# A change to a kernel

A Trainium2 kernel in Tile. Each change is traced through the code before it is run; then its result is given, and at the end why.

## The inputs

From the reference program:

~~~python
kernel_name = 'mk_xattn_ffn_d2_seqx_r4_e4d80d'
~~~

The reference program's inputs, by name, type and shape:

~~~text
x: float32 [2, 1024, 256]
ctx_768: float32 [2, 77, 192]
mask_BxS2_bk0: bool [2, 77]
L0_xattn_Wq: float32 [256, 256]
L0_xattn_bq: float32 [256]
L0_xattn_Wk: float32 [192, 256]
L0_xattn_bk: float32 [256]
L0_xattn_Wv: float32 [192, 256]
L0_xattn_bv: float32 [256]
L0_xattn_Wo: float32 [256, 256]
L0_xattn_bo: float32 [256]
L0_ffn_W1: float32 [1024, 256]
L0_ffn_b1: float32 [1024]
L0_ffn_W2: float32 [256, 1024]
L0_ffn_b2: float32 [256]
L1_xattn_ln_x_g: float32 [192]
L1_xattn_ln_x_b: float32 [192]
L1_xattn_ln_l_g: float32 [256]
L1_xattn_ln_l_b: float32 [256]
L1_xattn_qn_g: float32 [64]
L1_xattn_kn_g: float32 [64]
L1_xattn_Wq: float32 [256, 256]
L1_xattn_Wkv: float32 [512, 192]
L1_xattn_Wlkv: float32 [512, 256]
L1_xattn_Wo: float32 [256, 256]
L1_xattn_bo: float32 [256]
L1_ffn_gate_w: float32 [8, 256]
L1_ffn_gate_b: float32 [8]
L1_ffn_w1: float32 [8, 256, 1024]
L1_ffn_b1: float32 [8, 1024]
L1_ffn_w3: float32 [8, 256, 1024]
L1_ffn_b3: float32 [8, 1024]
L1_ffn_w2: float32 [8, 512, 256]
L1_ffn_b2: float32 [8, 256]
L1_ffn_sw1: float32 [256, 1024]
L1_ffn_sb1: float32 [1024]
L1_ffn_sw3: float32 [256, 1024]
L1_ffn_sb3: float32 [1024]
L1_ffn_sw2: float32 [512, 256]
L1_ffn_sb2: float32 [256]
~~~

## The kernel

This version passes the check below. Parts that the changes do not touch are left out, as marked.

~~~python
from contextlib import ExitStack
import concourse.bass as bass
import concourse.tile as tile
from concourse import mybir
from concourse._compat import with_exitstack
from concourse.bass import ts
from concourse.masks import make_identity
FP = mybir.dt.float32
BF = mybir.dt.bfloat16
U8 = mybir.dt.uint8
U32 = mybir.dt.uint32
I32 = mybir.dt.int32
AF = mybir.ActivationFunctionType
ALU = mybir.AluOpType
AX = mybir.AxisListType
PSUM = bass.MemoryType.PSUM
P = 128
B, S, D = 2, 1024, 256
NT = B * S // P
TB = S // P
KV, DC = 77, 192
HC = DC // 2
H0 = 8
H1, DH1 = 4, 64
HID = 1024
NE, I = 8, 512
NX = NE + 1
IC = I // P
NK = S + KV
REG = B * S
NS = 2 * B * S // P + NE - 1
RT = NE * REG + NE * P
W = D + 1 + NE
LN_EPS = 1e-5
Q_EPS = 1e-5
RMS_EPS = 1e-8
QB = 127.0
ALPHA, LIMIT = 1.702, 7.0
MAGIC = 12582912.0
FLT_MAX = 3.4028234663852886e38
C_BQ, C_BK, C_LG, C_LB, C_XG, C_XB, C_QG, C_KG = 0, 2, 4, 6, 8, 10, 12, 13
C_B1 = 14
C_B3 = C_B1 + 8
C_BV = C_B3 + 8
C_N = C_BV + 2
R_BO, R_BV, R_B1, R_B2, R_LBO, R_GB = 0, 256, 512, 1536, 1792, 2048
R_QG = R_GB + NE
R_KG = R_QG + 64
R_N = R_KG + 64
@with_exitstack
def tile_kernel(ctx: ExitStack, tc: tile.TileContext, a, out):
    nc = tc.nc
    const = ctx.enter_context(tc.tile_pool(name="const", bufs=1))
    small = ctx.enter_context(tc.tile_pool(name="small", bufs=2))
    dram = ctx.enter_context(tc.tile_pool(name="dram", bufs=1, space=bass.MemoryType.DRAM))
    esr = ctx.enter_context(ExitStack())
    rpool = esr.enter_context(tc.tile_pool(name="rows", bufs=1))
    esw = ctx.enter_context(ExitStack())
    first1 = esw.enter_context(tc.tile_pool(name="p0w", bufs=1))
    def load(name, shape, src, eng=None, pool=None):
        t = (pool or first1).tile(shape, FP, name=name, tag=name)
        (eng or nc.sync).dma_start(t, src)
        return t
    def chunks(name, p):
        return a[name].rearrange("(c p) e -> p c e", p=p)
# ... lines 66 to 69 left out
    xs = const.tile([P, NT, D], FP, name="xs", tag="xs")
    x = [xs[:, t, :] for t in range(NT)]
    def load_tokens(g):
        nc.sync.dma_start(
            xs[:, 4 * g : 4 * g + 4, :], a["x"][ts(g, 4 * P), :].rearrange("(t p) d -> p t d", p=P)
        )
# ... lines 76 to 86 left out
    ident = const.tile([P, P], FP, name="ident", tag="ident")
    make_identity(nc, ident)
    ones = const.tile([P, P], FP, name="ones", tag="ones")
    nc.gpsimd.memset(ones, 1.0)
    eps = const.tile([P, 1], FP, name="eps", tag="eps")
    nc.gpsimd.memset(eps, LN_EPS)
    xd = dram.tile([RT, W], FP, name="xd")
    spare_i = const.tile([P, 1], I32, name="spare_i", tag="spare_i")
    nc.gpsimd.iota(spare_i, pattern=[[0, 1]], base=B * S, channel_multiplier=1)
    empty = const.tile([P, 1, W], FP, name="empty", tag="empty")
    nc.gpsimd.memset(empty, 0.0)
    nc.gpsimd.tensor_copy(empty[:, 0, D : D + 1], spare_i)
    def ln_stats(srcs, n, p=P):
        mv = small.tile([P, TB, 2], FP, name="mv", tag="mv")
        rstd = small.tile([P, TB], FP, name="rstd", tag="rstd")
        for i in range(n):
            st = small.tile([P, 6], FP, name="st", tag="st", bufs=4)
            nc.vector.bn_stats(st[:p], srcs[i])
            nc.vector.bn_aggr(mv[:p, i, :], st[:p])
        nc.scalar.activation(rstd[:p, :n], mv[:p, :n, 1], AF.Sqrt, bias=eps[:p])
        nc.vector.reciprocal(rstd[:p, :n], rstd[:p, :n])
        return mv, rstd
    def ln_apply(dst, src, mv, rstd, i, p=P):
        nc.vector.tensor_scalar(
            dst, src, mv[:p, i, 0:1], rstd[:p, i : i + 1], ALU.subtract, ALU.mult
        )
    with ExitStack() as es:
        one = es.enter_context(tc.tile_pool(name="p0c", bufs=1, reuse_waits="tile"))
        pool = es.enter_context(tc.tile_pool(name="p0", bufs=2, reuse_waits="tile"))
        ps_x = es.enter_context(tc.tile_pool(name="ps_x0", bufs=1, space=PSUM))
        ps_t = es.enter_context(tc.tile_pool(name="ps_t0", bufs=2, space=PSUM))
        ps_h = es.enter_context(tc.tile_pool(name="ps_h0", bufs=2, space=PSUM))
        ps_o = es.enter_context(tc.tile_pool(name="ps_o0", bufs=1, space=PSUM))
        magic = one.tile([P, 1], FP, name="magic")
        nc.gpsimd.memset(magic, MAGIC)
        nomagic = one.tile([P, 1], FP, name="nomagic")
        nc.gpsimd.memset(nomagic, -MAGIC)
        NC = B * KV
        kvT = {}
        v0 = one.tile([KV, B, D], FP, name="v0")
        mT = one.tile([P, 2, NC], FP, name="mT")
        qb = one.tile([KV, B], FP, name="qb")
        def context_side(name, w, at):
            kvT[name] = one.tile([P, 2, NC], FP, name=name)
            for ec in range(2):
                pk = ps_t.tile([P, 512], FP, name="pk", tag="t")
                for c in range(2):
                    nc.tensor.matmul(
                        pk[:, :NC], w[:, c, ts(ec, P)], ctxT[:, c, :], start=(c == 0), stop=(c == 1)
                    )
                nc.scalar.activation(
                    kvT[name][:, ec, :], pk[:, :NC], AF.Identity, bias=cols[:, at + ec : at + ec + 1]
                )
        def keys():
            context_side("kT0", wk, C_BK)
            kT = kvT["kT0"]
            for dc in range(2):
                pk = ps_t.tile([P, 512], FP, name="pm", tag="t")
# ... lines 145 to 149 left out
            pk = ps_x.tile([P, 512], FP, name="pqb", tag="x")
# ... lines 151 to 160 left out
        def values_folded():
            context_side("vT0", wv, C_BV)
            for b in range(B):
                pv = ps_o.tile([P, D], FP, name="pv", tag="o")
                for c in range(2):
                    nc.tensor.matmul(
                        pv[:KV], kvT["vT0"][:, c, ts(b, KV)], wo[:, c, :], start=(c == 0), stop=(c == 1)
                    )
                nc.vector.tensor_tensor(v0[:, b, :], pv[:KV], bo0, ALU.add)
        scale = float(1.0 / (D // H0) ** 0.5)
        G = NT // 4
        stats, xnTs, ps = {}, {}, {}
        def measured(g):
            stats[g] = ln_stats(x[4 * g : 4 * g + 4], 4)
        def turned_tokens(g):
            mv, rstd = stats.pop(g)
            xnT = pool.tile([P, 2, 512], FP, name="xnT")
            for pair in range(2):
                pt = ps_t.tile([P, 2, 2, P], FP, name="pt", tag="t")
                for k in range(2):
                    i = 2 * pair + k
                    y = pool.tile([P, D], FP, name="y0")
# ... lines 183 to 187 left out
        def softmax(g):
            b, xnT = g // 2, xnTs.pop(g)
            s2 = ps_h.tile([P, 2, 512], FP, name="s", tag="h")
# ... lines 191 to 194 left out
            sT = pool.tile([KV, 512], FP, name="sT")
# ... lines 196 to 199 left out
            nm = small.tile([P, 4], FP, name="nm0")
            nc.vector.tensor_reduce(nm, s, AX.X, ALU.max, negate=True)
            nc.vector.tensor_scalar_mul(nm, nm, scale)
            p = pool.tile([P, 4, KV], FP, name="p", bufs=3)
            den = small.tile([P, 4], FP, name="den", bufs=3)
# ... lines 205 to 215 left out
        mv1 = one.tile([P, NT, 2], FP, name="mv1")
        rstd1 = one.tile([P, NT], FP, name="rstd1")
        xn = one.tile([P, NT, D], FP, name="xn1")
        ax = one.tile([P, NT], FP, name="ax")
        qx = one.tile([P, NT], FP, name="qx")
        def output(g):
            b, (p, den) = g // 2, ps.pop(g)
            pp = ps_x.tile([P, 512], FP, name="pp", tag="x")
            for k in range(4):
                nc.tensor.transpose(pp[:KV, ts(k, P)], p[:, k, :], ident)
            pT = pool.tile([KV, 512], FP, name="pT")
            nc.scalar.copy(pT, pp[:KV])
            for k in range(4):
                t = 4 * g + k
                py = ps_o.tile([P, D], FP, name="py", tag="o")
                nc.tensor.matmul(py, pT[:, ts(k, P)], v0[:, b, :], start=True, stop=True)
                nc.vector.scalar_tensor_tensor(
                    x[t], py, den[:, k : k + 1], x[t], ALU.mult, ALU.add
                )
                st = small.tile([P, 6], FP, name="st", tag="st", bufs=4)
                nc.vector.bn_stats(st, x[t])
                nc.vector.bn_aggr(mv1[:, t, :], st)
                nc.vector.tensor_scalar(xn[:, t, :], x[t], mv1[:, t, 0:1], None, ALU.subtract)
            gs = slice(4 * g, 4 * g + 4)
            nc.vector.tensor_reduce(ax[:, gs], xn[:, gs, :], AX.X, ALU.max, apply_absolute_value=True)
        def magnitude(name, w, n, m):
            wt = one.tile([P, n, m], BF, name=f"{name}_b")
            tot = one.tile([P, 1], FP, name=f"{name}_tot")
            nc.scalar.activation(wt, w, AF.Abs, accum_out=tot)
            pw = ps_o.tile([P, D], FP, name="pw", tag="o")
            nc.tensor.matmul(pw[:, :1], ones, tot, start=True, stop=True)
            ws = one.tile([P, 1], FP, name=f"{name}_s")
            nc.vector.tensor_scalar(ws, pw[:, :1], 1.0 / (P * n * m), Q_EPS, ALU.mult, ALU.max)
            inv = one.tile([P, 1], FP, name=f"{name}_inv")
            nc.vector.reciprocal(inv, ws)
            return wt, ws, inv
        def ternary(w, wt, inv):
            nc.scalar.activation(w, w, AF.Identity, bias=magic, scale=inv)
            nc.vector.tensor_scalar(w, w, MAGIC + 1.0, MAGIC - 1.0, ALU.min, ALU.max)
            nc.scalar.activation(wt, w, AF.Identity, bias=nomagic)
        def pieces(dst, src, rem, n):
            for j in range(n):
                nc.vector.tensor_copy(dst(j), src)
                if j < n - 1:
                    nc.vector.tensor_tensor(rem, src, dst(j), ALU.subtract)
                    src = rem
        NJ = 3
        b9 = one.tile([NJ * NJ, HID], BF, name="b9")
        def bias_pieces():
            bp = one.tile([P, NJ, HID // P], BF, name="bp")
            brem = one.tile([P, HID // P], FP, name="brem")
            pieces(lambda j: bp[:, j, :], bcol, brem, NJ)
            bp_d = dram.tile([NJ, HID], BF, name="bp_d")
            nc.gpsimd.dma_start(bp_d.rearrange("j (p n) -> p j n", p=P), bp)
            for i in range(NJ):
                nc.gpsimd.dma_start(b9[NJ * i : NJ * i + NJ, :], bp_d)
        def scales(b):
            bs = slice(b * TB, (b + 1) * TB)
            am, q, rs = ax[:, bs], qx[:, bs], rstd1[:, bs]
            nc.scalar.activation(rs, mv1[:, bs, 1], AF.Sqrt, bias=eps)
            nc.vector.reciprocal(rs, rs)
            nc.vector.tensor_tensor(am, am, rs, ALU.mult)
            nc.vector.tensor_scalar(am, am, Q_EPS, 1.0 / QB, ALU.max, ALU.mult)
            nc.vector.reciprocal(q, am)
            nc.vector.tensor_tensor(q, q, rs, ALU.mult)
            nc.vector.tensor_scalar(am, am, ws1, None, ALU.mult)
            r = one.tile([P, TB], FP, name="r")
            nc.vector.reciprocal(r, am)
            r3 = one.tile([P, NJ, TB], BF, name="r3")
            pieces(lambda j: r3[:, j, :], r, r, NJ)
            r9 = one.tile([P, TB, NJ, NJ], FP, name="r9")
            for i in range(NJ):
                nc.vector.tensor_copy(
                    r9[:, :, i, :], r3[:, i, :].unsqueeze(2).to_broadcast([P, TB, NJ])
                )
            rT = one.tile([NJ * NJ, TB * P], BF, name="rT", bufs=2)
            for g in range(2):
                pr = ps_t.tile([P, 512], FP, name="pr", tag="t")
# ... lines 294 to 299 left out
        def first(t, rT):
            nc.gpsimd.tensor_tensor(x[t], x[t], rows[:, :D], ALU.add)
            xq = pool.tile([P, D], FP, name="xq")
            nc.vector.tensor_scalar(xq, xn[:, t, :], qx[:, t : t + 1], MAGIC, ALU.mult, ALU.add)
            pt = ps_x.tile([P, 512], FP, name="ptx", tag="x")
            for c in range(2):
                nc.tensor.transpose(pt[:, ts(c, P)], xq[:, ts(c, P)], ident)
            xqT = pool.tile([P, 2, P], BF, name="xqT")
# ... lines 308 to 310 left out
            ph = ps_h.tile([P, 2, 512], FP, name="ph", tag="h")
            for n in range(2):
                nc.tensor.matmul(
                    ph[:, n, :], rT[:, ts(t % TB, P)], b9[:, ts(n, 512)], start=True, stop=False
                )
                for c in range(2):
# ... lines 317 to 320 left out
        def middle(t, ph):
            h = pool.tile([P, HID], FP, name="h", bufs=3)
# ... lines 323 to 325 left out
            if t == 1:
                fill = nc.sync.dma_start(
                    xd.rearrange("(n p) w -> p n w", p=P), empty.to_broadcast([P, RT // P, W])
                )
                tc.add_manual_dep(
# ... lines 331 to 336 left out
        def requantised(h):
            ah = small.tile([P, 2], FP, name="ah", bufs=4)
            nc.vector.tensor_reduce(ah[:, 0:1], h, AX.X, ALU.max, apply_absolute_value=True)
            nc.vector.tensor_scalar(ah[:, 0:1], ah[:, 0:1], Q_EPS, 1.0 / QB, ALU.max, ALU.mult)
            nc.vector.reciprocal(ah[:, 1:2], ah[:, 0:1])
            nc.vector.tensor_scalar(ah[:, 0:1], ah[:, 0:1], ws2, None, ALU.mult)
            nc.scalar.activation(h, h, AF.Identity, bias=magic, scale=ah[:, 1:2])
            return h, ah
        def second(t, hq, ah):
            hqT = pool.tile([P, 8, P], BF, name="hqT")
            for half in range(2):
                pt = ps_t.tile([P, 4, P], FP, name="pth", tag="t")
# ... lines 349 to 355 left out
            py = ps_o.tile([P, D], FP, name="py1", tag="o")
# ... lines 357 to 366 left out
        w1, ws1, inv1 = magnitude("w1", wf[0], 2, HID)
        softmax(1)
        output(0)
        for g in (2, 3):
            measured(g)
        ternary(wf[0], w1, inv1)
        output(1)
        bias_pieces()
        w2, ws2, inv2 = magnitude("w2", wf[1], 8, D)
        turned_tokens(2)
        rTs = {0: scales(0)}
        softmax(2)
        ternary(wf[1], w2, inv2)
        turned_tokens(3)
        softmax(3)
        rest = {1: lambda: output(2), 3: lambda: output(3), 5: lambda: rTs.update({1: scales(1)})}
        phs, hs, qs2 = {}, {}, {}
        for n in range(NT + 3):
            if n < NT:
                phs[n] = first(n, rTs[n // TB])
            if 0 <= n - 1 < NT:
                hs[n - 1] = middle(n - 1, phs.pop(n - 1))
            if 0 <= n - 2 < NT:
                qs2[n - 2] = requantised(hs.pop(n - 2))
            if n >= 3:
                second(n - 3, *qs2.pop(n - 3))
            if n in rest:
                rest[n]()
    esw.close()
    ess = ctx.enter_context(ExitStack())
    shw = ess.enter_context(tc.tile_pool(name="p3w", bufs=1, reuse_waits="tile"))
    HS = S // 2
    G = 2
    QW = 512
    LOW = -1e30
    LIM = 36.0
    with ExitStack() as es:
        one = es.enter_context(tc.tile_pool(name="p2c", bufs=1, reuse_waits="tile"))
        ps_s = es.enter_context(tc.tile_pool(name="ps_s2", bufs=3, space=PSUM))
        ps_m = es.enter_context(tc.tile_pool(name="ps_m2", bufs=1, space=PSUM))
        ps_v = es.enter_context(tc.tile_pool(name="ps_v2", bufs=1, space=PSUM))
        def weight(name, p, m):
            t = one.tile([p, 2, m], FP, name=f"s_{name}")
            nc.sync.dma_start(t, a[name].rearrange("(c p) e -> p c e", p=p))
            return t
        ctx_sb = one.tile([KV, B, DC], FP, name="ctx_sb")
        nc.sync.dma_start(ctx_sb, a["ctx"].rearrange("b k d -> k b d"))
        wkv = weight("L1_xattn_WkvT", HC, 2 * D)
        wq1 = weight("L1_xattn_WqT", P, D)
        wlkv = weight("L1_xattn_WlkvT", P, 2 * D)
        wo1 = weight("L1_xattn_WoT", P, D)
        mask8 = one.tile([P, B * KV], U8, name="mask8")
        nc.gpsimd.dma_start(mask8, a["mask"].partition_broadcast(P))
        mask8c = one.tile([KV, B], U8, name="mask8c")
        nc.gpsimd.dma_start(mask8c, a["mask"].rearrange("(b k) -> k b", b=B))
        sw1 = shw.tile([P, 2, 2 * I], FP, name="sw1")
        nc.sync.dma_start(sw1, a["moe_s1"])
        sw3 = shw.tile([P, 2, 2 * I], FP, name="sw3")
        nc.sync.dma_start(sw3, a["moe_s3"])
        sw2 = shw.tile([P, 4, D], FP, name="sw2")
        nc.sync.dma_start(sw2, a["moe_s2"])
        gw = shw.tile([P, 2, NE], FP, name="gw")
        nc.sync.dma_start(gw, a["gate_wT"].rearrange("(c p) e -> p c e", p=P))
        maskb = one.tile([P, B, KV], FP, name="maskb")
        nc.vector.tensor_copy(maskb.rearrange("p b k -> p (b k)"), mask8)
        nc.vector.tensor_scalar(maskb, maskb, -1.0, -LOW, ALU.add, ALU.mult)
        maskc = one.tile([KV, B], FP, name="maskc")
        nc.vector.tensor_copy(maskc, mask8c)
        nc.vector.tensor_scalar(maskc, maskc, -1.0, -LOW, ALU.add, ALU.mult)
        qg = one.tile([P, 1], FP, name="qg")
        nc.vector.tensor_scalar_mul(qg, cols[:, C_QG : C_QG + 1], float(DH1**-0.5))
        kg = cols[:, C_KG : C_KG + 1]
        eps2 = one.tile([P, 1], FP, name="eps2")
        nc.gpsimd.memset(eps2, LN_EPS * LN_EPS)
        gains = one.tile([P, DH1], FP, name="gains")
        nc.vector.tensor_tensor(
            gains,
            rows[:, R_QG - R_B2 : R_QG - R_B2 + DH1],
            rows[:, R_KG - R_B2 : R_KG - R_B2 + DH1],
            ALU.mult,
        )
        nc.scalar.activation(gains, gains, AF.Abs, scale=float(DH1**-0.5))
        qT = [one.tile([P, H1, S], FP, name=f"qT1_{b}") for b in range(B)]
        kT = [one.tile([P, H1, HS], FP, name=f"kT1_{b}") for b in range(B)]
        kTc = [one.tile([P, 2, KV], FP, name=f"kTc_{b}") for b in range(B)]
        v = [one.tile([P, TB + 1, D], FP, name=f"v1_{b}") for b in range(B)]
        ssq = one.tile([P, NT, 2, 2, H1], FP, name="ssq")
        inv = one.tile([P, NT, 2, H1], FP, name="inv")
        cssq = one.tile([KV, B, 2, H1], FP, name="cssq")
        bound = one.tile([P, 1], FP, name="bound")
        boundc = one.tile([KV, B], FP, name="boundc")
        flag = one.tile([1, 1], I32, name="flag")
        rden_d = dram.tile([B * TB // G * 2, G, G * P], FP, name="rden_d")
        def rms_inverse(dst, ss):
            nc.scalar.activation(dst, ss, AF.Sqrt)
            nc.vector.tensor_scalar(dst, dst, float(DH1**-0.5), RMS_EPS, ALU.mult, ALU.max)
            nc.vector.reciprocal(dst, dst)
        esp = es.enter_context(ExitStack())
        prep = esp.enter_context(tc.tile_pool(name="p2p", bufs=2, reuse_waits="tile"))
        def context(b):
            cmv, crstd = ln_stats([ctx_sb[:, b, :]], 1, KV)
            cx = prep.tile([KV, DC], FP, name="cx")
            ln_apply(cx, ctx_sb[:, b, :], cmv, crstd, 0, KV)
            pc = ps_m.tile([P, 512], FP, name="pc", tag="m")
            cxT = prep.tile([HC, 2, KV], FP, name="cxT")
# ... lines 472 to 482 left out
            pkv = ps_v.tile([P, 512], FP, name="pkv", tag="v")
            for c in range(2):
                nc.tensor.matmul(pkv[:KV], cxT[:, c, :], wkv[:, c, :], start=(c == 0), stop=(c == 1))
            ck = prep.tile([KV, H1, DH1], FP, name="ck")
            nc.scalar.copy(ck.rearrange("p h d -> p (h d)"), pkv[:KV, :D])
            nc.vector.tensor_copy(v[b][:KV, TB, :], pkv[:KV, D:])
            csq = prep.tile([KV, 2, H1, DH1], FP, name="csq")
            nc.scalar.activation(csq[:, 0], ck, AF.Square)
            nc.gpsimd.tensor_tensor(
                csq[:, 1], csq[:, 0], gains[:KV].unsqueeze(1).to_broadcast([KV, H1, DH1]), ALU.mult
            )
            nc.vector.tensor_reduce(cssq[:, b], csq, AX.X, ALU.add)
            ci = small.tile([KV, H1], FP, name="ci")
            rms_inverse(ci, cssq[:, b, 0])
            nc.vector.tensor_tensor(ck, ck, ci.unsqueeze(2).to_broadcast([KV, H1, DH1]), ALU.mult)
            for _ in range(2):
                nc.vector.tensor_tensor(cssq[:, b, 1], cssq[:, b, 1], ci, ALU.mult)
            pck = ps_m.tile([P, 512], FP, name="pck", tag="m")
# ... lines 501 to 504 left out
            nc.vector.tensor_scalar(
                kTc[b].rearrange("p h k -> p (h k)"), pck[:, : 2 * KV], kg, None, ALU.mult
            )
        def latents(b):
            mv = small.tile([P, TB, 2], FP, name="mvl")
            r2 = small.tile([P, TB], FP, name="r2")
            for i in range(TB):
                st = small.tile([P, 6], FP, name="st", tag="st", bufs=4)
                nc.vector.bn_stats(st, x[b * TB + i])
                nc.vector.bn_aggr(mv[:, i, :], st)
            nc.scalar.activation(r2, mv[:, :, 1], AF.Sqrt, bias=eps2, scale=1.0 + LN_EPS)
            nc.vector.reciprocal(r2, r2)
            return mv, r2
        def normed_T(b, i, mv, r2):
            y = prep.tile([P, D], FP, name="y")
            ln_apply(y, x[b * TB + i], mv, r2, i)
            pt = ps_s.tile([P, 2, 512], FP, name="pt2", tag="s")
            for c in range(2):
                nc.tensor.transpose(pt[:, 0, ts(c, P)], y[:, ts(c, P)], ident)
            lnT = prep.tile([P, 2, P], FP, name="lnT")
# ... lines 525 to 533 left out
        def projected(b, i, lnT):
            pp = ps_s.tile([P, 2, 512], FP, name="pp2", tag="s")
# ... lines 536 to 539 left out
            qk = prep.tile([P, 2, H1, DH1], FP, name="qk", bufs=4)
            nc.scalar.copy(qk.rearrange("p n h d -> p n (h d)"), pp[:, :, :D])
            nc.vector.tensor_copy(v[b][:, i, :], pp[:, 1, D:])
            sq = prep.tile([P, 2, 2 * H1, DH1], FP, name="sq")
            nc.scalar.activation(sq[:, 0], qk.rearrange("p n h d -> p (n h) d"), AF.Square)
            nc.gpsimd.tensor_tensor(
                sq[:, 1], sq[:, 0], gains.unsqueeze(1).to_broadcast([P, 2 * H1, DH1]), ALU.mult
            )
            t = b * TB + i
# ... lines 549 to 553 left out
        def query_T(b, i, qk, kk):
            t = b * TB + i
            nc.gpsimd.tensor_tensor(
                kk[:, :, i % 4, i // 4, :],
                qk[:, 1],
                inv[:, t, 1].unsqueeze(2).to_broadcast([P, H1, DH1]),
                ALU.mult,
            )
            two = prep.tile([P, H1, 2, DH1], FP, name="two")
            nc.vector.tensor_tensor(
                two,
                qk[:, 0].unsqueeze(2).to_broadcast([P, H1, 2, DH1]),
                inv[:, t, 0].unsqueeze(2).unsqueeze(3).to_broadcast([P, H1, 2, DH1]),
                ALU.mult,
            )
            pt = ps_s.tile([P, 2, 512], FP, name="pt3", tag="s")
            for h in range(H1):
                nc.tensor.transpose(pt[:, 0, ts(h, P)], two[:, h].rearrange("p n d -> p (n d)"), ident)
            nc.scalar.activation(
                qT[b][:, :, ts(i, P)], pt[:, 0].rearrange("p (h t) -> p h t", h=H1), AF.Copy, scale=qg
            )
        def keys_T(b, h, kk):
            kh = kk[:, h]
            pt = ps_m.tile([P, 512], FP, name="pt4", tag="m")
            for i in range(4):
                nc.tensor.transpose(pt[:, ts(i, P)], kh[:, i].rearrange("p n d -> p (n d)"), ident)
            nc.vector.tensor_scalar(kT[b][:, h, :], pt, kg, None, ALU.mult)
        def bounded():
            w = prep.tile([P, NT, 2, H1], FP, name="w", bufs=1)
            nc.vector.tensor_tensor(w, ssq[:, :, 1], inv, ALU.mult)
            nc.vector.tensor_tensor(w, w, inv, ALU.mult)
            most = prep.tile([P, 2], FP, name="most", bufs=1)
            nc.vector.tensor_reduce(most, w.rearrange("p t n h -> p n t h"), AX.XY, ALU.max)
            mostc = prep.tile([KV, 1], FP, name="mostc", bufs=1)
            nc.vector.tensor_reduce(mostc, cssq[:, :, 1], AX.XY, ALU.max)
            nc.vector.tensor_tensor(most[:KV, 1:2], most[:KV, 1:2], mostc, ALU.max)
            pm = ps_m.tile([P, 512], FP, name="pmost", tag="m")
            for n in range(2):
                nc.tensor.matmul(pm[:1, ts(n, P)], most[:, n : n + 1], ident, start=True, stop=True)
            two = prep.tile([1, 4], FP, name="mosts", bufs=1)
            nc.vector.tensor_reduce(
                two[:, :2], pm[:1, : 2 * P].rearrange("p (n k) -> p n k", n=2), AX.X, ALU.max
            )
            nc.vector.tensor_tensor(two[:, 2:3], two[:, 0:1], two[:, 1:2], ALU.mult)
            nc.vector.tensor_scalar(flag, two[:, 2:3], LIM * LIM, None, ALU.is_le)
            nc.scalar.activation(two[:, 3:4], two[:, 2:3], AF.Sqrt)
            nc.tensor.matmul(pm[:, 2 * P : 2 * P + 1], ones[:1], two[:, 3:4], start=True, stop=True)
            nc.vector.tensor_scalar_mul(bound, pm[:, 2 * P : 2 * P + 1], -1.0)
            nc.vector.tensor_tensor(boundc, maskc, bound[:KV].to_broadcast([KV, B]), ALU.add)
        lat = [latents(b) for b in range(B)]
        order = [(b, i) for b in range(B) for i in range(TB)]
        kks = [prep.tile([P, H1, 4, 2, DH1], FP, name=f"kk{b}", bufs=1) for b in range(B)]
# ... lines 606 to 608 left out
        for n in range(len(order) + 2):
# ... lines 610 to 616 left out
            if n >= 2:
                b, i = order[n - 2]
                query_T(b, i, qks.pop(n - 2), kks[b])
                if b == 1 and i in (1, 2, 3, 4):
                    keys_T(0, i - 1, kks[0])
        for h in range(H1):
            keys_T(1, h, kks[1])
        for t in range(NT):
            nc.gpsimd.tensor_tensor(x[t], x[t], rows[:, R_LBO - R_B2 : R_LBO - R_B2 + D], ALU.add)
        esp.close()
        E = mybir.EngineType
        in_order = {E.PE, E.DVE, E.Activation}
        def by_bound():
            with ExitStack() as es:
                work = es.enter_context(tc.tile_pool(name="p2w", bufs=2, reuse_waits="tile"))
# ... lines 632 to 634 left out
                RUN = 3
                state, oTs, todo = {}, {}, []
                def scores(u, n, hh):
                    b, g, c = units[u]
                    s = ps_s.tile([P, 2, 512], FP, name="s2", tag="s")
                    for r in range(2):
                        rs = slice(DH1 * r, DH1 * r + DH1)
                        if n < 4:
                            keys, h, k = kT[b][rs, 2 * c + hh, ts(n, P)], 2 * c + hh, P
                        else:
                            keys, h, k = kTc[b][rs, c, :], 2 * c + r, KV
                        nc.tensor.matmul(s[:k, r, :], keys, qT[b][rs, h, ts(g, QW)], start=True, stop=True)
                    return s
                def exponentials(u, n, hh, s):
                    b = units[u][0]
                    q = state[u]
                    p = work.tile([P, 2, 512], FP, name="p2", bufs=8)
# ... lines 652 to 665 left out
                def values(u, n):
                    b, g, c = units[u]
                    q = state[u]
                    if n == 0:
                        q["po"] = ps_v.tile([P, 512], FP, name="po2", tag="v")
                    for r in range(2 if n < 4 else 1):
                        for hh in range(2):
                            k, m = (P, 4 * r + n) if n < 4 else (KV, TB)
                            p = q["p"][n, hh][:, r] if n < 4 else q["p"][n, None][:KV, hh]
                            nc.tensor.matmul(
                                q["po"][ts(hh, DH1)],
                                v[b][:k, m, ts(2 * c + hh, DH1)],
                                p,
                                start=(n == 0 and r == 0),
                                stop=(n == 4),
                            )
                def sums(u):
                    q = state[u]
                    pm = ps_m.tile([P, 512], FP, name="pden", tag="m")
                    for hh in range(2):
                        nc.tensor.matmul(
                            pm[ts(hh, DH1)], ones[:, :DH1], q["acc"][hh][:, 0], start=True, stop=True
                        )
                    q["pm"] = pm
                def kept(u):
                    b, g, c = units[u]
                    if c == 0:
                        oTs[b, g] = work.tile([P, 2, QW], FP, name="oT2")
                    nc.scalar.copy(oTs[b, g][:, c], state[u]["po"])
                def divided(u):
                    b, g, c = units[u]
                    rb = work.tile([P, QW], FP, name="rb")
                    nc.vector.reciprocal(rb, state[u]["pm"])
                    oT = oTs[b, g]
                    nc.vector.tensor_tensor(oT[:, c], oT[:, c], rb, ALU.mult)
                    del state[u]
                    if c == 1:
                        todo.extend((b, g, i) for i in range(QW // P))
                def project(b, g, i):
                    pm = ps_m.tile([P, 512], FP, name="py2", tag="m")
                    for c in range(2):
                        nc.tensor.matmul(
                            pm[:, :D], oTs[b, g][:, c, ts(i, P)], wo1[:, c, :], start=(c == 0), stop=(c == 1)
                        )
                    t = b * TB + g * (QW // P) + i
                    nc.vector.tensor_tensor(x[t], pm[:, :D], x[t], ALU.add)
                steps = [(u, *o) for u in range(len(units)) for o in of]
                runs = [steps[i : i + RUN] for i in range(0, len(steps), RUN)]
                parts = {0: (0,), 1: (1, 2), 2: (3, 4)}
                for r in range(len(runs) + 1):
                    made = []
                    if r < len(runs):
                        for u, n, hh in runs[r]:
                            if (n, hh) == (0, 0):
                                state[u] = dict(
                                    p={},
                                    acc=[work.tile([P, 2, 512], FP, name=f"acc{k}") for k in range(2)],
                                )
                            made.append((u, n, hh, scores(u, n, hh)))
                    for m in made:
                        exponentials(*m)
                    w = r - 1
                    if w >= 0:
                        u, part = w // 3, w % 3
                        for n in parts[part]:
                            values(u, n)
                        if part == 2:
                            kept(u)
                        if part == 0 and u > 0:
                            sums(u - 1)
                            divided(u - 1)
                        elif todo:
                            project(*todo.pop(0))
                            if part == 2 and todo:
                                project(*todo.pop(0))
                u = len(units) - 1
                sums(u)
                divided(u)
                while todo:
                    project(*todo.pop(0))
        def by_row():
            with ExitStack() as es:
                work = es.enter_context(tc.tile_pool(name="p2v", bufs=2, reuse_waits="tile"))
                es.enter_context(tc.manual_schedule(engines=in_order))
                def context_scores(b, i):
                    pm = ps_m.tile([P, 512], FP, name="pcs", tag="m")
                    for h in range(H1):
                        rs = slice(DH1 * (h % 2), DH1 * (h % 2) + DH1)
                        nc.tensor.matmul(
                            pm[:, ts(h, KV)], qT[b][rs, h, ts(i, P)], kTc[b][rs, h // 2, :], start=True, stop=True
                        )
                    sc = work.tile([P, H1, KV], FP, name="sc", bufs=2 * G)
                    nc.vector.tensor_tensor(
                        sc,
                        pm[:, : H1 * KV].rearrange("p (h k) -> p h k", h=H1),
                        maskb[:, b, :].unsqueeze(1).to_broadcast([P, H1, KV]),
                        ALU.add,
                    )
                    nmc = small.tile([P, H1], FP, name="nmc", bufs=2 * G)
                    nc.vector.tensor_reduce(nmc, sc, AX.X, ALU.max, negate=True)
                    return sc, nmc
                def scores(b, i, h):
                    s = ps_s.tile([P, 2, 512], FP, name="s2", tag="s")
                    for n in range(2):
                        for r in range(2):
                            rs = slice(DH1 * r, DH1 * r + DH1)
                            nc.tensor.matmul(
                                s[:, r, ts(n, HS // 2)],
                                qT[b][rs, h, ts(i, P)],
                                kT[b][rs, h, ts(n, HS // 2)],
                                start=True,
                                stop=True,
                            )
                    return s
                def largest(b, i, h, s, nmc):
                    nm0 = small.tile([P, 1], FP, name="nm0a", bufs=4)
                    nc.vector.tensor_reduce(nm0, s, AX.XY, ALU.max, negate=True)
                    nm = small.tile([P, 1], FP, name="nm", bufs=4)
                    nc.vector.tensor_tensor(nm, nm0, nmc[:, h : h + 1], ALU.min)
                    return nm
                def exponentials(b, i, h, s, sc, nm, pc, dens, j):
                    p = work.tile([P, 2, 512], FP, name="p2", bufs=3)
                    nc.scalar.activation(p, s, AF.Exp, bias=nm, accum_out=dens[:, j : j + 1])
                    nc.scalar.activation(pc[:, j, :], sc[:, h, :], AF.Exp, bias=nm)
                    return s, p
                def turned(s, p):
                    for n in (4, 5, 6, 7, 0, 1, 2, 3):
                        nc.tensor.transpose(s[:, n // 4, ts(n % 4, P)], p[:, n // 4, ts(n % 4, P)], ident)
                def kept(s, pT, k, n, copy):
                    copy(pT[:, 4 * n : 4 * n + 4, ts(k, P)], s[:, n].rearrange("p (n t) -> p n t", n=4))
                def turned_context(pc, pT):
                    pm = ps_m.tile([P, 512], FP, name="pct", tag="m")
                    for j in range(2 * G):
                        nc.tensor.transpose(pm[:KV, ts(j, P)], pc[:, j, :], ident)
                    nc.vector.tensor_copy(
                        pT[:KV, :, TB, :], pm[:KV].rearrange("p (g n t) -> p n g t", g=G, n=2)
                    )
                def denominators(u, pc, dens):
                    dc = small.tile([P, 2 * G], FP, name="dc")
# ... lines 805 to 807 left out
                    rb = work.tile([P, G * P], FP, name="rb")
                    if u == N // U - 1:
                        pm = ps_m.tile([P, 512], FP, name="prb", tag="m")
                        for k in range(G):
                            for hh in range(2):
                                nc.tensor.matmul(
                                    pm[ts(hh, DH1), ts(k, P)],
                                    dens[:, 2 * k + hh : 2 * k + hh + 1].to_broadcast([P, DH1]),
                                    ident,
                                    start=True,
                                    stop=True,
                                )
                        nc.scalar.copy(rb, pm[:, : G * P])
                        return rb
                    for hh in range(2):
# ... lines 823 to 826 left out
                    for hh in range(2):
                        nc.sync.dma_start(rb[ts(hh, DH1)], rden_d[u, hh].partition_broadcast(DH1))
                    return rb
                def values(b, c, pT, po, blocks):
                    for n in blocks:
                        k = P if n < TB else KV
                        for hh in range(2):
                            nc.tensor.matmul(
                                po[ts(hh, DH1), : G * P],
                                v[b][:k, n, ts(2 * c + hh, DH1)],
                                pT[:k, hh, n, :],
                                start=(n == 0),
                                stop=(n == TB),
                            )
                def project(b, g, oT, i):
                    pm = ps_m.tile([P, 512], FP, name="py2", tag="m")
                    for c in range(2):
                        nc.tensor.matmul(
                            pm[:, :D], oT[:, c, ts(i, P)], wo1[:, c, :], start=(c == 0), stop=(c == 1)
                        )
                    t = b * TB + g * G + i
                    nc.vector.tensor_tensor(x[t], pm[:, :D], x[t], ALU.add)
                steps = [
                    (b, g, c, k, hh)
# ... lines 851 to 856 left out
                U = 2 * G
                N = len(steps)
# ... lines 859 to 861 left out
                for n in range(N + 4 + 2 * U):
# ... lines 863 to 871 left out
                    if n < N:
# ... lines 873 to 877 left out
                        if j == 0:
                            unit[n // U] = dict(
                                pc=work.tile([P, U, KV], FP, name="pc2"),
                                dens=small.tile([P, U], FP, name="dens", bufs=3),
                                pT=work.tile([P, 2, TB + 1, G * P], FP, name="pT2"),
                            )
                        q = unit[n // U]
                        s = scores(b, i, h)
                        sc, nmc = ctxs[b, i]
                        nm = largest(b, i, h, s, nmc)
                        now = (b, i, h, s, sc, nm, q["pc"], q["dens"], j)
                        if n % 2 == 1:
                            if n == 1:
# ... lines 891 to 900 left out
                    if 0 <= w and w // U in unit:
# ... lines 902 to 904 left out
                        if j == 1:
                            q["po"] = ps_v.tile([P, 512], FP, name="po2", tag="v")
                        if j in parts:
                            values(b_, c_, q["pT"], q["po"], parts[j])
                        if j == U - 1:
                            if c_ == 0:
                                oTs[b_, g_] = work.tile([P, 2, G * P], FP, name="oT2")
# ... lines 912 to 922 left out
    with ExitStack() as es:
        one = es.enter_context(tc.tile_pool(name="p3c", bufs=1, reuse_waits="tile"))
        tiles_p = es.enter_context(tc.tile_pool(name="p3", bufs=2, reuse_waits="tile"))
        whole = es.enter_context(tc.tile_pool(name="p3s", bufs=1, reuse_waits="tile"))
        esc = es.enter_context(ExitStack())
        pool = esc.enter_context(tc.tile_pool(name="p3r", bufs=2, reuse_waits="tile"))
        own = esc.enter_context(tc.tile_pool(name="p3o", bufs=1, reuse_waits="tile"))
        ps_h = es.enter_context(tc.tile_pool(name="ps_h3", bufs=5, space=PSUM, reuse_waits="tile"))
        ps_t = es.enter_context(tc.tile_pool(name="ps_t3", bufs=1, space=PSUM, reuse_waits="tile"))
        ps_o = es.enter_context(tc.tile_pool(name="ps_o3", bufs=2, space=PSUM, reuse_waits="tile"))
        gb = own.tile([P, NE], FP, name="gb")
        nc.sync.dma_start(gb, a["rows"][R_GB : R_GB + NE].partition_broadcast(P))
        b2 = one.tile([P, NX * D], FP, name="b2")
        nc.sync.dma_start(b2, a["moe_b2"].partition_broadcast(P))
        rank = own.tile([P, NE], FP, name="rank")
        region = own.tile([P, NE], FP, name="region")
# ... lines 939 to 941 left out
        thr = own.tile([P, NT], FP, name="thr")
        for k in range(NT):
            nc.gpsimd.memset(thr[:, k : k + 1], float(k * P))
        sidx_i = own.tile([P, NS], I32, name="sidx_i")
        nc.gpsimd.iota(sidx_i, pattern=[[1, NS]], base=0, channel_multiplier=0)
        sidx = own.tile([P, NS], FP, name="sidx")
        nc.vector.tensor_copy(sidx, sidx_i)
        names_i = own.tile([P, NE], I32, name="names_i")
        nc.gpsimd.iota(names_i, pattern=[[1, NE]], base=0, channel_multiplier=0)
        names = own.tile([P, NE], FP, name="names")
        nc.vector.tensor_copy(names, names_i)
        before = own.tile([P, P], FP, name="before")
# ... lines 954 to 962 left out
        again = own.tile([P, NE, TB], FP, name="again")
        nc.gpsimd.memset(again, 1.0)
        nc.gpsimd.memset(again[:, :, 0:1], 0.0)
        comb = own.tile([P, NT, NE], FP, name="comb")
        xn = own.tile([P, NT, W], FP, name="xn3")
        number = own.tile([P, NT], I32, name="number")
        nc.gpsimd.iota(number, pattern=[[P, NT]], base=0, channel_multiplier=1)
        nc.gpsimd.tensor_copy(xn[:, :, D], number)
        xnT = whole.tile([P, 2, B * S], FP, name="xnT3")
        sel = [own.tile([P, NT, NE], FP, name=f"sel{k}") for k in range(2)]
        rk = own.tile([P, NT, NE], FP, name="rk")
        to_x = own.tile([P, NT, 2], U32, name="to_x")
        def wide(ap, n=TB):
            return ap.unsqueeze(2).to_broadcast([P, n, NE])
        def across(ap, n=TB):
            return ap.unsqueeze(1).to_broadcast([P, n, NE])
        scatters = []
        base = None
        def normalised(b):
            mv, rstd = ln_stats(x[b * TB : (b + 1) * TB], TB)
            for j in range(TB // 2):
                pt = ps_h.tile([P, 2, 2, P], FP, name="pt4", tag="h")
                for k in range(2):
                    i = 2 * j + k
                    t = b * TB + i
                    ln_apply(xn[:, t, :D], x[t], mv, rstd, i)
                    for c in range(2):
                        nc.tensor.transpose(pt[:, c, k, :], xn[:, t, ts(c, P)], ident)
                o = b * S + j * 2 * P
                nc.scalar.copy(xnT[:, :, o : o + 2 * P], pt.rearrange("p c k t -> p c (k t)"))
        def routed(b, base):
            bs = slice(b * TB, (b + 1) * TB)
            pl = ps_o.tile([P, TB, NE], FP, name="pl", tag="o")
            for i in range(TB):
# ... lines 997 to 1004 left out
            sc = pool.tile([P, TB, NE], FP, name="sc")
            red = small.tile([P, TB], FP, name="red")
            nc.vector.tensor_reduce(red, pl, AX.X, ALU.max)
            nc.vector.tensor_tensor(sc, pl, wide(red), ALU.subtract)
            nc.scalar.activation(sc, sc, AF.Exp)
            nc.vector.tensor_reduce(red, sc, AX.X, ALU.add)
            nc.vector.reciprocal(red, red)
            nc.vector.tensor_tensor(sc, sc, wide(red), ALU.mult)
            bi = pool.tile([P, TB, NE], FP, name="bi")
            nc.vector.tensor_tensor(bi, sc, across(gb), ALU.add)
            for k in range(2):
                oh = sel[k][:, bs, :]
# ... lines 1017 to 1023 left out
            both = pool.tile([P, TB, NE], FP, name="both")
            nc.vector.tensor_tensor(both, sel[0][:, bs, :], sel[1][:, bs, :], ALU.add)
            cb = comb[:, bs, :]
            nc.vector.tensor_tensor(cb, sc, both, ALU.mult)
            nc.gpsimd.tensor_copy(xn[:, bs, D + 1 :], cb)
            pr = ps_o.tile([P, 2, TB, NE], FP, name="pr", tag="o")
            nc.tensor.matmul(pr[:, 0], before, both, start=True, stop=True)
            nc.tensor.matmul(pr[:, 1], ones, both, start=True, stop=True)
            raw = pool.tile([P, NE, TB], FP, name="raw")
            nc.vector.tensor_copy(raw, pr[:, 1].rearrange("p i e -> p e i"))
            cnt = raw
            if base is not None:
                cnt = pool.tile([P, NE, TB], FP, name="cnt")
                nc.vector.tensor_copy(cnt, raw)
                nc.vector.tensor_tensor(cnt[:, :, 0], cnt[:, :, 0], base, ALU.add)
            run = pool.tile([P, NE, TB], FP, name="run")
# ... lines 1040 to 1047 left out
            base = small.tile([P, NE], FP, name="base")
# ... lines 1049 to 1053 left out
            at = pool.tile([P, TB, NE], FP, name="at")
            nc.vector.tensor_tensor(at, rk[:, bs, :], across(region), ALU.add)
            posf = small.tile([P, TB, 2], FP, name="posf")
            for k in range(2):
                mine = pool.tile([P, TB, NE], FP, name="mine")
# ... lines 1059 to 1074 left out
        def shared_hidden(blk, ic, hT):
            def side(half, name):
                f = half * 4 + ic
                p1 = ps_h.tile([P, 512], FP, name=f"p1{name}", tag="h")
                p3 = ps_h.tile([P, 512], FP, name=f"p3{name}", tag="h")
# ... lines 1080 to 1084 left out
                u = whole.tile([P, 512], FP, name=f"u{name}", tag=f"u{name}", bufs=2)
# ... lines 1086 to 1092 left out
            sg = whole.tile([P, 512], FP, name="sg")
# ... lines 1094 to 1099 left out
        def shared_out(blk, hT):
            for k in range(4):
                t = blk * 4 + k
                nc.vector.tensor_tensor(x[t], x[t], b2[:, NE * D :], ALU.add)
                py = ps_o.tile([P, D], FP, name="py3", tag="o")
                for ic in range(4):
                    nc.tensor.matmul(py, hT[:, ic, ts(k, P)], sw2[:, ic, :], start=(ic == 0), stop=(ic == 3))
                nc.vector.tensor_tensor(x[t], py, x[t], ALU.add)
                firsts.append(nc.sync.dma_start(out[ts(t, P), :], x[t]))
        def hidden(blk, behind=None, ics=range(4), hT=None):
            if hT is None:
                hT = whole.tile([P, 4, 512], FP, name="hTs", bufs=2)
            for ic in ics:
                shared_hidden(blk, ic, hT)
                if ic == 0 and behind is not None:
                    shared_out(*behind)
            return blk, hT
# ... lines 1117 to 1122 left out
        over = pool.tile([P, NE, NT], FP, name="over")
        nc.vector.tensor_tensor(
            over,
            base.unsqueeze(2).to_broadcast([P, NE, NT]),
            thr.unsqueeze(1).to_broadcast([P, NE, NT]),
            ALU.is_gt,
        )
        tiles = own.tile([P, NE], FP, name="tiles")
        nc.vector.tensor_reduce(tiles, over, AX.X, ALU.add)
        upto = own.tile([P, NE], FP, name="upto")
        nc.vector.tensor_tensor_scan(upto, ones[:, :NE], tiles, 0.0, ALU.mult, ALU.add)
        past = one.tile([P, NS, NE], FP, name="past")
        nc.vector.tensor_tensor(
            past,
            sidx.unsqueeze(2).to_broadcast([P, NS, NE]),
            across(upto, NS),
            ALU.is_ge,
        )
        whose = own.tile([P, NS], FP, name="whose")
        nc.vector.tensor_reduce(whose, past, AX.X, ALU.add)
        nc.vector.tensor_tensor(past, past, across(tiles, NS), ALU.mult)
        start = own.tile([P, NS], FP, name="start")
# ... lines 1145 to 1149 left out
        table = one.tile([1, 3, NS], I32, name="table")
# ... lines 1151 to 1153 left out
        nc.vector.tensor_tensor(
            past, whose.unsqueeze(2).to_broadcast([P, NS, NE]), across(names, NS), ALU.is_equal
        )
        ew = a["moe_w"].rearrange("e n p f -> p (e n) f")
        bias = one.tile([P, NE * 4 * IC], FP, name="bias")
        nc.gpsimd.dma_start(bias, a["moe_b13"])
        def weights(s):
            e = nc.sync.value_load(table[0:1, 0, s : s + 1], min_val=0, max_val=NE - 1)
            ws = []
            for n in range(5):
                t = tiles_p.tile([P, 2 * I], FP, name=f"mw{n}", bufs=3)
                nc.sync.dma_start(t, ew[:, bass.ds(e * 5 + n, 1), :])
                ws.append(t)
            return ws[:4], ws[4]
        def fetched(s):
            r = nc.sync.value_load(table[0:1, 1, s : s + 1], min_val=0, max_val=RT - P)
            xg = tiles_p.tile([P, W], FP, name="xg", bufs=3)
            nc.sync.dma_start(xg, xd[bass.ds(r, P), :])
            return (xg, *(early.pop(s) if s in early else weights(s)))
# ... lines 1173 to 1178 left out
        def turned_rows(xg):
            pt = ps_t.tile([P, 2, P], FP, name="ptx3", tag="tx")
            for c in range(2):
                nc.tensor.transpose(pt[:, c, :], xg[:, ts(c, P)], ident)
            xgT = tiles_p.tile([P, 2, P], FP, name="xgT")
            nc.scalar.copy(xgT, pt)
            return xgT
        def product(xgT, w, name):
            pw = ps_h.tile([P, IC, P], FP, name=name, tag="h")
            for f in range(IC):
                for c in range(2):
                    nc.tensor.matmul(
                        pw[:, f, :],
                        w[:, c * I + f * P : c * I + (f + 1) * P],
                        xgT[:, c, :],
                        start=(c == 0),
                        stop=(c == 1),
                    )
            return pw
        def biased(pw, e, at, name):
            u = tiles_p.tile([P, IC, P], FP, name=name, bufs=1 if name == "u1l" else 2)
            by = bias[:, bass.ds(e * (4 * IC) + at, IC)]
            nc.vector.tensor_tensor(u, pw, by.unsqueeze(2).to_broadcast([P, IC, P]), ALU.add)
            return u
        adds = []
        def second(hT, w2, e, w, at):
            py = ps_o.tile([P, D], FP, name="pye", tag="o")
            for c in range(4):
                nc.tensor.matmul(py, hT[:, c, :], w2[:, ts(c, D)], start=(c == 0), stop=(c == 3))
            y = tiles_p.tile([P, D], FP, name="ye")
# ... lines 1209 to 1217 left out
            for other in adds[-1:] or firsts:
                tc.add_manual_dep(
# ... lines 1220 to 1225 left out
        E = mybir.EngineType
        es.enter_context(tc.manual_schedule(engines={E.SP, E.PE, E.DVE, E.Activation, E.Pool}))
        got = {}
        def run(start, stop):
# ... lines 1230 to 1233 left out
            for s in range(start, stop + 1):
                last = s == stop
                if s > start:
# ... lines 1237 to 1239 left out
                    h = tiles_p.tile([P, IC, P], FP, name="hs")
# ... lines 1241 to 1251 left out
                if not last:
                    sg = tiles_p.tile([P, IC, P], FP, name="sge", bufs=1)
# ... lines 1254 to 1257 left out
                    at = tiles_p.tile([P, 1], U32, name="at_y", bufs=4)
                    nc.vector.tensor_copy(at, xg[:, D : D + 1])
                    w = tiles_p.tile([P, 1], FP, name="w_y", bufs=4)
                    mine = tiles_p.tile([P, NE], FP, name="mine")
# ... lines 1262 to 1277 left out
def _layout(i):
# ... lines 1279 to 1281 left out
    def halves(w):
        return np.concatenate([w[..., 0::2], w[..., 1::2]], axis=-1)
    def experts(n):
        return np.concatenate([i[f"L1_ffn_{n}"], i[f"L1_ffn_s{n}"][None]], axis=0)
    cols = np.zeros((P, C_N), f32)
    def put(at, v, p=P):
        cols[:p, at : at + v.size // p] = v.reshape(-1, p).T
# ... lines 1289 to 1295 left out
    put(C_QG, np.tile(i["L1_xattn_qn_g"], 2))
    put(C_KG, np.tile(i["L1_xattn_kn_g"], 2))
# ... lines 1298 to 1314 left out
    def chunked(w):
        return w.reshape(-1, P, w.shape[-1]).swapaxes(0, 1)
# ... lines 1317 to 1347 left out
def kernel(**inputs):
# ... lines 1349 to 1352 left out
    for name, v in _layout(inputs).items():
        arrays[f"in_{name}_dram"] = v
        args[name] = nc.dram_tensor(
            f"in_{name}_dram", v.shape, mybir.dt.from_np(v.dtype), kind="ExternalInput"
        ).ap()
    out = nc.dram_tensor("out_0_dram", (B * S + P, D), FP, kind="ExternalOutput").ap()
# ... lines 1359 to 1363 left out
~~~

## The check

Each version is built for the chip and then run in the instruction-level simulator with its race detector on. The run must end, and the outputs must be finite and agree with the reference within bounds. A version can fail by a data race, a semaphore race, a deadlock, NaN or inf, wrong values, a read of memory that it has not written, or a refusal by the build. The simulator fills memory that was never written with NaN and refuses most reads of bytes that still belong to an earlier tile. Tile gives a tile its slot at its first write; tiles of one tag take their slots in the order in which the code first writes them, while other ready work may be reordered; a deadlock over slots is found when the kernel is built. The race detector takes semaphore waits and drains, with what follows from them, as order. Queue order serves between TensorE's matmuls and transposes, except in the row-tile case below; on another engine it does not order a compute instruction's write after an earlier compute instruction's read, whatever the distance. It also counts as data races, when nothing orders them, two engines on one PSUM bank and 32-partition quadrant, reads included; two matmuls from different row tiles of one tiling mode into one bank and quadrant; and two Pool instructions in which different Q7 cores both read or both write the same 16 partitions, the cores being counted from each operand's start partition. A wait on an engine's compute instruction covers its earlier compute instructions. Most reads of SBUF or PSUM bytes last written under another tensor's name are refused, padding included.

## Change 1, to the kernel above

~~~diff
--- before.py
+++ after.py
@@ -399,7 +399,7 @@
     G = 2
     QW = 512
     LOW = -1e30
-    LIM = 36.0
+    LIM = 1.0
     with ExitStack() as es:
         one = es.enter_context(tc.tile_pool(name="p2c", bufs=1, reuse_waits="tile"))
         ps_s = es.enter_context(tc.tile_pool(name="ps_s2", bufs=3, space=PSUM))
~~~

### Trace

1. The diff has one hunk: `LIM = 36.0` becomes `LIM = 1.0`. No tile, shape, pool tag, PSUM bank or instruction is added or removed. The only printed use is in `bounded`: `nc.vector.tensor_scalar(flag, two[:, 2:3], LIM * LIM, None, ALU.is_le)`. The immediate goes from 1296.0 to 1.0, and the result lands in the I32 tile `flag`.

2. What is `two[:, 2:3]`? `w = ssq[:, :, 1] * inv * inv` is the gain-weighted square sum of each normalised query (n = 0) and key (n = 1). `most` takes its maximum over tiles and heads, `mostc` folds in the context keys, and the matmuls with `ident` carry the maximum across partitions. The product of the two maxima is the squared Cauchy-Schwarz bound on a score.

3. In numbers: `gains = |qg * kg| * 64**-0.5`, so 0.125 for gains near 1. An RMS-normalised row of 64 elements has a square sum of 64, so each maximum is about 8 and the product about 64. That gives 64 <= 1296 (flag 1) before the change and 64 <= 1.0 false (flag 0) after it. The gain values come from `setup_inputs`, which is not printed. Only gains with a product below about 1/8 would leave the flag at 1, and the run would then be unchanged.

4. The reader of `flag`, and the calls of `bounded`, `by_bound` and `by_row`, are in left-out lines. The printed lines show two definitions of the same attention: `by_bound` alongside `bound` and `boundc`, and `by_row` with its own maximum in `largest`. Both end in `nc.vector.tensor_tensor(x[t], pm[:, :D], x[t], ALU.add)`. The flag is computed at run time and only an immediate changes, so the build sees the same instructions and allocations. What changes is that `by_row` very likely runs where `by_bound` ran, so its printed lines need tracing.

5. Are the inputs of `by_row` written? `qT[b]` is written by `query_T` for i = 0..7, `kT[b][:, h, :]` by `keys_T` for all four heads of both batches, `kTc[b]` and `v[b][:KV, TB, :]` by `context`, and `maskb` from `mask8`. `values` reads block n = 8 with `k = KV`, matching the 77 rows written in `v` and in `pT[:KV, :, TB, :]`.

6. Key order: `kk[:, :, i % 4, i // 4, :]` puts token tile i in column block i % 4 and row half i // 4. So `s[:, r, :]` holds tiles 4r..4r+3, and `kept` writes them to `pT[:, 4 * n : 4 * n + 4, ts(k, P)]`. Block 0 meets `v[b][:, 0]`, block 5 meets tile 5, block 7 tile 7. The order agrees.

7. Do row tiles collide in `scores`? r = 0 (rows 0..63) writes `s[:, 0]` and r = 1 (rows 64..127) writes `s[:, 1]`, each 512 fp32, one bank apiece. They stay apart. The second `start=True` in a bank clears bits only, and nothing accumulates there.

8. Do row tiles collide in `context_scores`? All four matmuls write one tile, `pm = ps_m.tile([P, 512], FP, name="pcs", tag="m")`, a single 2 KiB bank. With `rs = slice(DH1 * (h % 2), DH1 * (h % 2) + DH1)`:
h = 0: rows 0..63, columns 0..76.
h = 1: rows 64..127, columns 77..153.
h = 2: rows 0..63, columns 154..230.
h = 3: rows 64..127, columns 231..307.
Each contracts 64 rows and writes all 128 partitions, so all four quadrants, in one tiling mode.

9. What orders h = 0 and h = 1? They are consecutive TensorE instructions with disjoint columns, and no printed line stands between them. The function is printed whole. Tile gives two TensorE instructions queue order only, and the check does not accept that across row tiles of one tiling mode in one bank and quadrant. The Trainium skill, PSUM — Partial Sum Buffer, states that different row tiles cannot access one bank at the same time, that software must synchronise them, and that disjoint addresses in one bank and quadrant still collide. `by_bound` writes `s[:k, r, :]`, one bank per row tile, so it never met this.

10. Remaining places: `values` writes `po[ts(hh, DH1)]` on different quadrants per hh with operands from partition 0, so each group keeps its bits. `exponentials` reads `s` on ScalarE after `nm`, which follows the VectorE read of `s`. The `rden_d` stores and the step loop are partly left out and stay unjudged.

11. Weighing: no build change is seen, and values agree where traced. `context_scores` feeds `largest` through `nmc`, so it runs in the first unit of `by_row`, and its h = 0, h = 1 pair is unordered on every schedule. The forecast is a PSUM bank race there, conditional on the flag falling to 0 and selecting `by_row`.

Verdict before the run: it fails with a data race (chance of passing: 24 in 100).

### Result

The version failed with a data race.

~~~text
PsumBankConflict: PSUM bank conflict (core 0): PE WRITE(pcs_2948) and the earlier PE WRITE(pcs_2948) both use PSUM bank 6, partitions 0-31, and nothing orders them: the earlier instruction is PE instruction #942 and engine PE is only synchronized with PE instructions through #941. PSUM collision: two Tensor Engine matmuls from different row tiles (stationary operands at SBUF partitions 0 and 64, tiling mode 64x128) write the same PSUM bank quadrant (partitions 0-127 and 0-127) without ordering. The PE array runs different row tiles of one tiling mode concurrently; on trn2 this is NRT error 1004 (PSUM_COLLISION) at 4 or more fp32 columns per matmul and silently wrong sums at 1-2 columns.
Prior Instruction I-2949 :  PE Matmult wait:S[PE_49]>=1045 out=[dt.float32@pcs_2948_set:[[512, 128], [1, 77]]] in=[dt.float32@kTc_0_1448_set:[[154, 64], [1, 77]], dt.float32@qT1_0_1444_set:[[4096, 64], [1, 128]]] start_tensor_calc=True stop_tensor_calc=True tile_size=(64, 128) tile_position=(0, 0) 
Current Instruction I-2950 :  PE Matmult out=[dt.float32@pcs_2948_set+77:[[512, 128], [1, 77]]] in=[dt.float32@kTc_0_1448_set+9856:[[154, 64], [1, 77]], dt.float32@qT1_0_1444_set+263168:[[4096, 64], [1, 128]]] start_tensor_calc=True stop_tensor_calc=True tile_size=(64, 128) tile_position=(64, 0) 
~~~

## Trying a fix

Step 8's banking and step 9's missing order are the message: I-2949 is h = 0 at tile position (0, 0), I-2950 is h = 1 at (64, 0), offset 77, both 64x128 in `pcs`, bank 6. `LIM = 1.0` exposed it through `by_row`. A repair must separate row halves; `ps_s`, `ps_m`, `ps_v` already fill eight banks, so separate them in time.

~~~diff
--- before.py
+++ after.py
@@ -749,17 +749,20 @@
                 es.enter_context(tc.manual_schedule(engines=in_order))
                 def context_scores(b, i):
-                    pm = ps_m.tile([P, 512], FP, name="pcs", tag="m")
-                    for h in range(H1):
-                        rs = slice(DH1 * (h % 2), DH1 * (h % 2) + DH1)
-                        nc.tensor.matmul(
-                            pm[:, ts(h, KV)], qT[b][rs, h, ts(i, P)], kTc[b][rs, h // 2, :], start=True, stop=True
-                        )
                     sc = work.tile([P, H1, KV], FP, name="sc", bufs=2 * G)
-                    nc.vector.tensor_tensor(
-                        sc,
-                        pm[:, : H1 * KV].rearrange("p (h k) -> p h k", h=H1),
-                        maskb[:, b, :].unsqueeze(1).to_broadcast([P, H1, KV]),
-                        ALU.add,
-                    )
+                    for r in range(2):
+                        rs = slice(DH1 * r, DH1 * r + DH1)
+                        pm = ps_m.tile([P, 512], FP, name="pcs", tag="m")
+                        for c in range(2):
+                            nc.tensor.matmul(
+                                pm[:, ts(c, KV)],
+                                qT[b][rs, 2 * c + r, ts(i, P)],
+                                kTc[b][rs, c, :],
+                                start=True,
+                                stop=True,
+                            )
+                        for c in range(2):
+                            nc.vector.tensor_tensor(
+                                sc[:, 2 * c + r, :], pm[:, ts(c, KV)], maskb[:, b, :], ALU.add
+                            )
                     nmc = small.tile([P, H1], FP, name="nmc", bufs=2 * G)
                     nc.vector.tensor_reduce(nmc, sc, AX.X, ALU.max, negate=True)
~~~

Tag `m` has one slot, so the odd heads' first matmul waits for the VectorE adds, which themselves wait for the even heads' matmuls. Each tile then holds one row half only. No space is added, and these adds need no later TensorE work, so a slot deadlock is unlikely. `sc` keeps its head order. The main risk is a second fault in `by_row`, whose step loop is partly left out and may never have run before. Chance of passing: 73 in 100.

The patched version passed the check.

The run confirms that emptying `pcs` between the row halves removes the collision in the simulator; the patched version was not run on a chip. It cures the fault and keeps `LIM = 1.0`. With one slot under tag `m`, the odd heads' matmuls now wait for the even heads' adds, and one add becomes four. The eight banks are full, but that does not force a separation in time: a tile of tag `s` in `ps_s` spans two banks and could hold one row half in each, as in `scores`.

## Why change 1 failed

The deciding rule comes from the check and the message: queue order does not serve between two matmuls from different row tiles of one tiling mode that write one PSUM bank and quadrant. The lines of `context_scores` also stand in the passing kernel; likely `flag` kept the run in `by_bound` there (the branch is left out). The Trainium skill's PSUM page measures the error at 4 or more fp32 columns, so at 77 a chip taking this path would be harmed too (not run on a chip).

The trace in hindsight. The forecast was right, and steps 8 and 9 decided it. The result settles the doubt of steps 3 and 4: `by_row` ran with `LIM = 1.0`. Step 3 rested on gains assumed near 1, step 4 on the left-out branch, and step 5 on the left-out calls of `context`. Steps 5 to 7 and 10 are borne out in the simulator only: the patched version leaves the lines they trace unchanged and passes.

To carry over. When a changed threshold feeds a run-time flag, trace the path that the flag newly selects as if it were new code. There, check that matmuls from different row tiles of one tiling mode (here operands that start at partitions 0 and 64) write different PSUM banks or different quadrants, or that the later one is ordered by an explicit drain or by a wait that covers the earlier one's completion, directly or through another engine's read of its result. Disjoint columns of one bank and quadrant do not keep them apart.
